# Mamba selective scan gated by a quantised feed-forward branch, with residual

A Trainium2 kernel in raw Bass, and a series of changes to it. Each change is traced through the code, then its result is given.

The kernel normalises `x` and feeds it to a Mamba branch and to a block-quantised feed-forward branch, then multiplies the two and adds `x`; here `S` is 512, `B` 4, `NH` 2 and `NS` 16. After a prologue of projections, each state step runs as a pipeline. The tensor engine spreads the B and C rows over 128 partitions into PSUM banks 3, 4 and 5, the scalar engine copies B to `bsb` and writes decays to banks 0 and 1, gpsimd forms `dbu`, the vector engine scans into `hb` and multiplies into `hc`, and the tensor engine sums `hc` in banks 6 and 7. During the first batch the tensor and scalar engines also finish the feed-forward work of batches 2 and 3 through bank 2. Counting semaphores, some started with credits, order every buffer slot and bank.

## The inputs

The reference program's inputs, by name, type and shape:

~~~text
L0_attn_x: float32 [4, 512, 128]
L0_attn_W_in: float32 [128, 512]
L0_attn_conv_w: float32 [256, 1, 4]
L0_attn_conv_b: float32 [256]
L0_attn_W_x: float32 [256, 32]
L0_attn_W_dt: float32 [256, 256]
L0_attn_b_dt: float32 [256]
L0_attn_A_log: float32 [16]
L0_attn_D: float32 [256]
L0_attn_W_out: float32 [256, 128]
L0_ffn_w_fc: float32 [512, 128]
L0_ffn_b_fc: float32 [512]
L0_ffn_w_proj: float32 [128, 512]
L0_ffn_b_proj: float32 [128]
~~~

## The kernel

This version passes the check below.

~~~python
import concourse.bass as bass
from concourse import mybir
from contextlib import ExitStack
def mamba_gated_ffn_kernel(
    nc: bass.Bass,
    x: bass.AP,
    W_in: bass.AP,
    conv_w: bass.AP,
    conv_b: bass.AP,
    W_x: bass.AP,
    W_dt: bass.AP,
    b_dt: bass.AP,
    A_log: bass.AP,
    D: bass.AP,
    W_out: bass.AP,
    w_fc: bass.AP,
    b_fc: bass.AP,
    w_proj: bass.AP,
    b_proj: bass.AP,
    out: bass.AP,
):
    f32 = mybir.dt.float32
    i32 = mybir.dt.int32
    bf16 = mybir.dt.bfloat16
    ALU = mybir.AluOpType
    ACT = mybir.ActivationFunctionType
    AXX = mybir.AxisListType.X
    P = 128
    B, S, DM = x.shape
    DI = W_dt.shape[0]
    NH = DI // P
    NS = A_log.shape[0]
    TAPS = conv_w.shape[2]
    PAD = TAPS - 1
    HID = w_fc.shape[0]
    KC = HID // P
    TB = S // P
    NB = B * TB
    QB = 32
    M_BITS = 3
    MAGIC = 1.5 * 2.0 ** (23 - M_BITS)
    EXP_MASK = 0x7F800000
    SIGN_OFF = 0x7FFFFFFF
    TINY = 2.0 ** -126
    EPS = 1e-5
    SPLIT = 3
    R = 2 * NS
    x_v = x.rearrange("b (k p) m -> b p k m", p=P)
    out_v = out.rearrange("b (k p) m -> b p k m", p=P)
    ctx = ExitStack()
    with ctx:
        def sb(name, shape, dt=f32):
            return ctx.enter_context(nc.sbuf_tensor(name, shape, dt))
        def sem(name):
            return ctx.enter_context(nc.semaphore(name))
        win = sb("win", [P, 2 * DI])
        wk = sb("wk", [P, TAPS, DI])
        taps = sb("taps", [P, NH, TAPS])
        cb = sb("cb", [P, NH])
        wx3 = sb("wx3", [P, NH, SPLIT, R])
        wdt = sb("wdt", [P, NH, DI])
        bdt = sb("bdt", [P, NH])
        alog = sb("alog", [P, NS])
        aexp = sb("aexp", [P, NS])
        aneg = sb("aneg", [P, NS])
        dskip = sb("dskip", [P, NH])
        diagd = sb("diagd", [P, NH, P])
        wout = sb("wout", [P, NH, DM])
        wfc = sb("wfc", [P, KC, DM])
        wpj = sb("wpj", [P, HID])
        wam = sb("wam", [P, 2 * HID // QB])
        wmg = sb("wmg", [P, 2 * HID // QB])
        wq = sb("wq", [P, 2, HID], bf16)
        wqT = sb("wqT", [P, 2, HID], bf16)
        bias = sb("bias", [SPLIT, HID + DM])
        bhi = sb("bhi", [SPLIT, 2, HID + DM], bf16)
        bres = sb("bres", [SPLIT, 2, HID + DM])
        later = sb("later", [SPLIT, 2])
        bsp = sb("bsp", [SPLIT, HID + DM], bf16)
        ones3 = sb("ones3", [SPLIT, P], bf16)
        ident = sb("ident", [P, P])
        identb = sb("identb", [P, P], bf16)
        sel = sb("sel", [SPLIT * R, R, P], bf16)
        xt = sb("xt", [P, NB, DM])
        xn = sb("xn", [P, NB, DM])
        stat = sb("stat", [P, NB, 6])
        mv = sb("mv", [P, NB, 2])
        std = sb("std", [P, NB])
        rstd = sb("rstd", [P, NB])
        eps = sb("eps", [P, 2])
        xam = sb("xam", [P, NB * DM // QB])
        xmg = sb("xmg", [P, NB * DM // QB])
        xqs = sb("xqs", [P, 2, NB, DM], bf16)
        xq, xqT = xqs[:, 0, :, :], xqs[:, 1, :, :]
        xnT = sb("xnT", [P, B * (PAD + S)])
        xnTb = xnT[:, :].rearrange("p (b s) -> p b s", b=B)
        xc = sb("xc", [P, NH, B, S])
        sz = sb("sz", [P, NH, B, S])
        dts = sb("dts", [P, NH, B, S])
        spv = sb("spv", [P, NH, B, S])
        dtu = spv
        bct = sb("bct", [2 * R, S])
        parts = sb("parts", [SPLIT * R, B, S], bf16)
        hf = sb("hf", [P, 2, TB, HID])
        ham = sb("ham", [P, 2, TB * HID // QB])
        hmg = sb("hmg", [P, 2, TB * HID // QB])
        hq = sb("hq", [P, 2, TB, HID], bf16)
        hqT = sb("hqT", [P, TB, KC, P], bf16)
        g = xn
        cw = hq[:, 0, :, :].rearrange("p a c -> p (a c)").bitcast(f32)
        wtmp = hqT[:, :, :, :].rearrange("p a c t -> p (a c t)").bitcast(f32)
        RB, RH, RC = 4, 2, 4
        bsb = sb("bsb", [P, RB, S])
        dbu = sb("dbu", [P, RB, NH * S])
        hb = xnT[:, 0:RH * NH * S].rearrange("p (r s) -> p r s", r=RH)
        hc = hf[:, :, :, :].rearrange("p a t m -> p (a t m)").rearrange("p (r s) -> p r s", r=RC)
        xin = dbu[:, :, :].rearrange("p r s -> p (r s)")[:, 0:(B - 1) * NH * (PAD + S)].rearrange(
            "p (b h s) -> p b h s", b=B - 1, h=NH)
        yg = sb("yg", [P, NH, S])
        ps = ctx.enter_context(nc.psum_tensor("ps", [P, 8, S], f32))
        ld_x = [sem(f"ld_x{b}") for b in range(B)]
        ld_in = sem("ld_in")
        ld_w = sem("ld_w")
        s_id = sem("s_id")
        s_ident = sem("s_ident")
        s_sel = sem("s_sel")
        s_wk = sem("s_wk")
        s_wm = sem("s_wm")
        s_hm = sem("s_hm")
        s_dtu = sem("s_dtu")
        s_dbu = sem("s_dbu")
        s_v = sem("s_v")
        s_var = sem("s_var")
        s_xn = sem("s_xn")
        s_xmg = sem("s_xmg")
        s_xq = sem("s_xq")
        s_wmg = sem("s_wmg")
        s_wq = sem("s_wq")
        s_bsp = sem("s_bsp")
        s_aneg = sem("s_aneg")
        s_diag = sem("s_diag")
        s_pad = sem("s_pad")
        s_conv = sem("s_conv")
        s_parts = sem("s_parts")
        s_abs = sem("s_abs")
        s_dt = sem("s_dt")
        s_hmg = sem("s_hmg")
        s_hq = sem("s_hq")
        s_scan = sem("s_scan")
        s_hc = sem("s_hc")
        s_yfree = sem("s_yfree")
        s_og = sem("s_og")
        s_res = sem("s_res")
        s_std = sem("s_std")
        s_tev = sem("s_tev")
        s_u = sem("s_u")
        s_mev = sem("s_mev")
        s_vev = sem("s_vev")
        s_hi = sem("s_hi")
        s_gev = sem("s_gev")
        s_g = sem("s_g")
        s_aexp = sem("s_aexp")
        s_spe = sem("s_spe")
        s_ln = sem("s_ln")
        s_bsb = sem("s_bsb")
        s_da = sem("s_da")
        s_tps = sem("s_tps")
        s_mps = sem("s_mps")
        s_vps = sem("s_vps")
        s_bcps = sem("s_bcps")
        s_gps = sem("s_gps")
        s_bps = sem("s_bps")
        s_cps = sem("s_cps")
        s_sum = sem("s_sum")
        s_ops = sem("s_ops")
        s_out = sem("s_out")
        T_BANK, M_BANK, BC_BANK, V_BANK, G_BANK = (0, 1), (2, 3, 4), (5, 1, 5, 4), (6, 7), 0
        DA_BANK, BB_BANK, CB_BANK, Y_BANK, O_BANK = 0, 3, (4, 5), 6, 2
        CREDIT_SCAN, CREDIT_B, CREDIT_SUM = NH * RB, RB, NH * RC
        CREDIT_DA = CREDIT_SCAN - NH + 1
        LEAD, LEAD_COPY = 4, 2
        GATE_AT, PROJ_AT, FINAL_AT = 1, 3, 9
        SKIP_AT = 9
        SILU_AT, STEPS_AT = 15, 13
        BACK_AT = 0
        BACK_LAG = 4
        T_W, T_XQ = B, B + 2
        M_STEPS = ["in0", "in1", "in2", "in3", "fc0", "fc1", "fc2", "fc3"]
        V_STEPS = ["dt0", "dt1", "dt2", "hq0", "dt3", "hq1", "hq2", "hq3"]
        BACK = 2
        BACK_STEPS = [(b, j) for b in range(BACK, B) for j in range(NH + 1)]
        M_SLOTS, V_SLOTS = 2 * NH, NH
        assert M_SLOTS == TB and V_SLOTS == TB * KC // 8
        def in_part(b, i):
            return (i + NH) % M_SLOTS if b == 0 else i
        def m_slot(step, j):
            return M_SLOTS * M_STEPS.index(step) + j
        def v_slot(step, j):
            return V_SLOTS * V_STEPS.index(step) + j
        def conv_done(b, k, j):
            return ((b - 1) * TAPS + k) * NH + j + 1
        def back_step(n):
            k, off = divmod(n - BACK_AT, 2)
            return BACK_STEPS[k] if off == 0 and 0 <= k < len(BACK_STEPS) else None
        def tbank(i):
            return ps[:, T_BANK[i % 2], :]
        def mbank(i):
            return ps[:, M_BANK[i % 3], :]
        def vbank(i):
            return ps[:, V_BANK[i % 2], :]
        def flat(ap):
            return ap.rearrange("p a c -> p (a c)")
        def blocks(ap):
            return ap.rearrange("p (a c) -> p a c", c=QB)
        def spread(ap):
            return ap.unsqueeze(2).broadcast_to([ap.shape[0], ap.shape[1], QB])
        block = ctx.enter_context(nc.Block())
        IN_LOADS = [
            (win[:, :], W_in),
            (cw, conv_w.rearrange("d o k -> o (d k)").broadcast_to([P, DI * TAPS])),
            (cb[:, :], conv_b.rearrange("(h p) -> p h", p=P)),
            (taps[:, :, :], conv_w.rearrange("(h p) o k -> p h (o k)", p=P)),
        ]
        W_LOADS = [
            (wfc[:, :, :], w_fc.rearrange("(c p) k -> p c k", p=P)),
            (wpj[:, :], w_proj),
            (bias[:, 0:HID], b_fc.unsqueeze(0).broadcast_to([SPLIT, HID])),
            (bias[:, HID:HID + DM], b_proj.unsqueeze(0).broadcast_to([SPLIT, DM])),
            (wdt[:, :, :], W_dt.rearrange("(h p) n -> p h n", p=P)),
            (bdt[:, :], b_dt.rearrange("(h p) -> p h", p=P)),
            (alog[:, :], A_log.unsqueeze(0).broadcast_to([P, NS])),
            (dskip[:, :], D.rearrange("(h p) -> p h", p=P)),
            (wout[:, :, :], W_out.rearrange("(h p) n -> p h n", p=P)),
        ] + [(wx3[:, :, k, :], W_x.rearrange("(h p) n -> p h n", p=P)) for k in range(SPLIT)]
        IN_LOADED, LOADED = 16 * len(IN_LOADS), 16 * len(W_LOADS)
        @block.sync
        def _(sp):
            with nc.allow_non_contiguous_dma(reason="per-channel vectors, one element per partition"):
                sp.dma_start(xt[:, 0:TB, :], x_v[0]).then_inc(ld_x[0], 16)
                for dst, src in IN_LOADS:
                    sp.dma_start(dst, src).then_inc(ld_in, 16)
                for b in range(1, B):
                    sp.dma_start(xt[:, b * TB:(b + 1) * TB, :], x_v[b]).then_inc(ld_x[b], 16)
                for dst, src in W_LOADS:
                    sp.dma_start(dst, src).then_inc(ld_w, 16)
            for b in range(B):
                sp.wait_ge(s_res, b + 1)
                sp.dma_start(out_v[b], xt[:, b * TB:(b + 1) * TB, :]).then_inc(s_out, 16)
            sp.wait_ge(s_out, 16 * B)
        @block.gpsimd
        def _(pool):
            pool.memset(ident[:, :], 0.0).then_inc(s_id, 1)
            pool.memset(ones3[:, :], 1.0).then_inc(s_id, 1)
            pool.wait_ge(s_id, 1)
            pool.affine_select(out=ident[:, :], in_=ident[:, :], compare_op=ALU.not_equal, fill=1.0, base=0,
                               pattern=[[-1, P]], channel_multiplier=1).then_inc(s_ident, 1)
            pool.wait_ge(s_ident, 1)
            pool.tensor_copy(identb[:, :], ident[:, :]).then_inc(s_ident, 1)
            pool.wait_ge(ld_in, IN_LOADED)
            pool.tensor_tensor(wk[:, :, :], win[:, 0:DI].unsqueeze(1).broadcast_to([P, TAPS, DI]),
                               cw.rearrange("p (d k) -> p k d", k=TAPS), ALU.mult).then_inc(s_wk, 1)
            pool.wait_ge(s_wmg, 1)
            pool.tensor_tensor(blocks(wtmp[:, 0:HID]), blocks(flat(wfc[:, :, :])), spread(wmg[:, 0:HID // QB]),
                               ALU.add).then_inc(s_wm, 1)
            pool.tensor_tensor(blocks(wtmp[:, HID:2 * HID]), blocks(wpj[:, :]), spread(wmg[:, HID // QB:]),
                               ALU.add).then_inc(s_wm, 1)
            pool.memset(sel[:, :, :], 0.0).then_inc(s_id, 1)
            pool.wait_ge(s_id, 3)
            for k in range(SPLIT):
                pool.affine_select(out=sel[:, :, :], in_=sel[:, :, :], compare_op=ALU.not_equal, fill=1.0,
                                   base=-R * k, pattern=[[-1, R], [0, P]], channel_multiplier=1).then_inc(s_sel, 1)
                pool.wait_ge(s_sel, k + 1)
            for b in range(B):
                pool.wait_ge(s_hmg, b + 1)
                pool.tensor_tensor(blocks(flat(hf[:, b % 2, :, :])), blocks(flat(hf[:, b % 2, :, :])), spread(hmg[:, b % 2, :]),
                                   ALU.add).then_inc(s_hm, 1)
                if b == 0:
                    pool.wait_ge(s_wk, 1)
                if b >= 2:
                    pool.wait_ge(s_vps, v_slot(f"hq{b - 2}", V_SLOTS - 1) + 1)
                pool.wait_ge(s_hm, b + 1)
                pool.tensor_tensor(blocks(flat(hq[:, b % 2, :, :])), blocks(flat(hf[:, b % 2, :, :])),
                                   spread(hmg[:, b % 2, :]), ALU.subtract).then_inc(s_hq, 1)
            def dbu_unit(b, n, unit, ready):
                pool.wait_ge(s_dtu, ready)
                pool.wait_ge(s_bsb, unit)
                pool.tensor_tensor(dbu[:, n % RB, :].rearrange("p (h s) -> p h s", h=NH), dtu[:, :, b, :],
                                   bsb[:, n % RB, :].unsqueeze(1).broadcast_to([P, NH, S]),
                                   ALU.mult).then_inc(s_dbu, 1)
            for n in range(NS):
                dbu_unit(0, n, n + 1, 1)
            with pool.Fori(1, B) as b:
                for n in range(NS):
                    dbu_unit(b, n, pool.snap(pool.to_reg(b * NS + (n + 1))), B)
        @block.scalar
        def _(act):
            act.wait_ge(s_pad, 2)
            act.activation(eps[:, 1:2], eps[:, 0:1], ACT.Sqrt).then_inc(s_std, 1)
            def deviation(b):
                act.wait_ge(s_var, b + 1)
                act.activation(std[:, b * TB:(b + 1) * TB], mv[:, b * TB:(b + 1) * TB, 1], ACT.Sqrt,
                               bias=eps[:, 0:1]).then_inc(s_std, 1)
            def t_out(i, dst, src):
                act.wait_ge(s_tps, i + 1)
                act.activation(dst, src, ACT.Copy).then_inc(s_tev, 1)
            def x_out(b):
                t_out(b, xnTb[:, b, PAD:PAD + S], tbank(b))
            def silus(b):
                for at in range(2 * NH):
                    i, j = m_slot(f"in{b}", at), in_part(b, at)
                    act.wait_ge(s_mps, i + 1)
                    if j < NH and b >= 1:
                        act.activation(xin[:, b - 1, j, PAD:PAD + S], mbank(i), ACT.Copy).then_inc(s_mev, 1)
                    elif j < NH:
                        act.activation(xc[:, j, b, :], mbank(i), ACT.Silu, bias=cb[:, j:j + 1]).then_inc(s_mev, 1)
                    else:
                        act.activation(sz[:, j - NH, b, :], mbank(i), ACT.Silu).then_inc(s_mev, 1)
            def conv_silu(b):
                for j in range(NH):
                    act.wait_ge(s_conv, conv_done(b, TAPS - 1, j))
                    act.activation(xc[:, j, b, :], xc[:, j, b, :], ACT.Silu, bias=cb[:, j:j + 1]).then_inc(s_u, 1)
            def gelus(b):
                if b >= 2:
                    act.wait_ge(s_hq, b - 1)
                for j in range(TB):
                    i = m_slot(f"fc{b}", j)
                    act.wait_ge(s_mps, i + 1)
                    act.activation(hf[:, b % 2, j, :], mbank(i), ACT.Gelu).then_inc(s_mev, 1)
            def hq_out(b, j):
                i = v_slot(f"hq{b}", j)
                src = vbank(i) if b < BACK else ps[:, O_BANK, :]
                act.wait_ge(s_vps, i + 1)
                act.activation(hqT[:, 2 * j:2 * j + 2, :, :],
                               src.bitcast(bf16).rearrange("p (a c t) -> p a c t", a=2, c=KC),
                               ACT.Copy).then_inc(s_vev, 1)
            def g_out(b):
                act.wait_ge(s_gps, b + 1)
                act.activation(g[:, b * TB:(b + 1) * TB, :],
                               ps[:, G_BANK if b < BACK else O_BANK, :].rearrange("p (a c) -> p a c", c=DM),
                               ACT.Copy).then_inc(s_gev, 1)
            def bc_out(b):
                act.wait_ge(s_bcps, b + 1)
                act.activation(parts[:, b, :], ps[0:SPLIT * R, BC_BANK[b], :], ACT.Copy).then_inc(s_hi, 1)
            def dt_out(b):
                for j in range(NH):
                    i = v_slot(f"dt{b}", j)
                    act.wait_ge(s_vps, i + 1)
                    act.activation(spv[:, j, b, :], vbank(i), ACT.Identity, bias=bdt[:, j:j + 1]).then_inc(s_vev, 1)
            def sp_exp(b):
                act.wait_ge(s_abs, b + 1)
                act.activation(dts[:, :, b, :], dts[:, :, b, :], ACT.Exp, scale=-1.0).then_inc(s_spe, 1)
            def sp_ln(b):
                act.wait_ge(s_spe, b + 1)
                act.activation(dts[:, :, b, :], dts[:, :, b, :], ACT.Ln, bias=1.0).then_inc(s_ln, 1)
            def silu_ffn():
                act.wait_ge(s_gev, B)
                act.activation(g[:, :, :], g[:, :, :], ACT.Silu).then_inc(s_g, 1)
            def b_copy(unit, n):
                act.wait_ge(s_bps, unit + 1)
                act.activation(bsb[:, n % RB, :], ps[:, BB_BANK, :], ACT.Copy).then_inc(s_bsb, 1)
            deviation(0)
            x_out(0)
            deviation(1)
            x_out(1)
            deviation(2)
            deviation(3)
            act.wait_ge(ld_in, IN_LOADED)
            silus(0)
            x_out(2)
            silus(1)
            x_out(3)
            silus(2)
            silus(3)
            for k in range(2):
                t_out(T_W + k, wqT[:, k, :], tbank(T_W + k).bitcast(bf16)[:, 0:HID])
            for b in range(B):
                t_out(T_XQ + b, xqT[:, b * TB:(b + 1) * TB, :],
                      tbank(T_XQ + b).bitcast(bf16)[:, 0:S].rearrange("p (a c) -> p a c", c=P))
            conv_silu(1)
            gelus(0)
            gelus(1)
            act.wait_ge(ld_w, LOADED)
            dt_out(0)
            bc_out(0)
            conv_silu(2)
            conv_silu(3)
            dt_out(1)
            gelus(2)
            dt_out(2)
            gelus(3)
            for j in range(V_SLOTS):
                hq_out(0, j)
            bc_out(1)
            dt_out(3)
            act.activation(aexp[:, :], alog[:, :], ACT.Exp).then_inc(s_aexp, 1)
            sp_exp(0)
            g_out(0)
            sp_exp(1)
            sp_exp(2)
            for j in range(V_SLOTS):
                hq_out(1, j)
            sp_exp(3)
            sp_ln(0)
            bc_out(2)
            g_out(1)
            sp_ln(1)
            b_copy(0, 0)
            sp_ln(2)
            bc_out(3)
            b_copy(1, 1)
            sp_ln(3)
            def batch(b, last, reg):
                for n in range(NS):
                    ahead = n + LEAD_COPY
                    if not (reg or last) and back_step(n - BACK_LAG):
                        batch_of, j = back_step(n - BACK_LAG)
                        if j < V_SLOTS:
                            hq_out(batch_of, j)
                        else:
                            g_out(batch_of)
                    if n == SILU_AT and not (reg or last):
                        silu_ffn()
                    if ahead < NS or not last:
                        b_copy(b * NS + ahead, ahead)
                    for j in range(NH):
                        seen = b * (NH * NS) + (NH * n + j + CREDIT_DA)
                        if reg:
                            seen = act.snap(act.to_reg(seen))
                        act.wait_ge(s_aneg, 1)
                        act.wait_ge(s_scan, seen)
                        act.activation(ps[:, DA_BANK + j, 1:S], dts[:, j, b, 1:S], ACT.Exp,
                                       scale=aneg[:, n:n + 1]).then_inc(s_da, 1)
            act.wait_ge(s_dt, 1)
            batch(0, False, False)
            act.wait_ge(s_dt, B)
            with act.Fori(1, B - 1) as b:
                batch(b, False, True)
            batch(B - 1, True, False)
        @block.vector
        def _(v):
            chain = [0]
            def link(ins):
                chain[0] += 1
                ins.then_inc(s_v, 1)
            def linked():
                v.wait_ge(s_v, chain[0])
            v.memset(xnTb[:, :, 0:PAD], 0.0).then_inc(s_pad, 1)
            v.memset(xin[:, :, :, 0:PAD], 0.0)
            v.memset(eps[:, 0:1], EPS).then_inc(s_pad, 1)
            def stats(b):
                v.wait_ge(ld_x[b], 16)
                for k in range(b * TB, (b + 1) * TB):
                    link(v.bn_stats(stat[:, k, :], xt[:, k, :]))
                linked()
                for k in range(b * TB, (b + 1) * TB):
                    last = v.bn_aggr(mv[:, k, :], stat[:, k, :])
                last.then_inc(s_var, 1)
            def normalise(b):
                v.wait_ge(s_std, b + 2)
                link(v.reciprocal(rstd[:, b * TB:(b + 1) * TB], std[:, b * TB:(b + 1) * TB]))
                v.wait_ge(s_var, b + 1)
                linked()
                for k in range(b * TB, (b + 1) * TB):
                    v.tensor_scalar(xn[:, k, :], xt[:, k, :], mv[:, k, 0:1], rstd[:, k:k + 1],
                                    ALU.subtract, ALU.mult).then_inc(s_xn, 1)
            for b in range(B):
                stats(b)
                normalise(b)
            def exponent(am, mg, done):
                link(v.tensor_scalar(am.bitcast(i32), am.bitcast(i32), EXP_MASK, None, ALU.bitwise_and))
                linked()
                v.tensor_scalar(mg, am, TINY, MAGIC, ALU.max, ALU.mult).then_inc(done, 1)
            v.wait_ge(ld_w, LOADED)
            link(v.tensor_reduce(wam[:, 0:HID // QB], blocks(flat(wfc[:, :, :])), AXX, ALU.max,
                                 apply_absolute_value=True))
            link(v.tensor_reduce(wam[:, HID // QB:], blocks(wpj[:, :]), AXX, ALU.max, apply_absolute_value=True))
            linked()
            exponent(wam[:, :], wmg[:, :], s_wmg)
            v.wait_ge(s_xn, NB)
            link(v.tensor_reduce(xam[:, :], blocks(flat(xn[:, :, :])), AXX, ALU.max, apply_absolute_value=True))
            linked()
            exponent(xam[:, :], xmg[:, :], s_xmg)
            v.wait_ge(s_xmg, 1)
            link(v.tensor_tensor(blocks(flat(hf[:, 0, :, :])), blocks(flat(xn[:, :, :])), spread(xmg[:, :]), ALU.add))
            linked()
            v.tensor_tensor(blocks(flat(xq)), blocks(flat(hf[:, 0, :, :])), spread(xmg[:, :]), ALU.subtract).then_inc(s_xq, 1)
            v.wait_ge(s_wm, 2)
            v.wait_ge(s_wmg, 1)
            for k in range(2):
                v.tensor_tensor(blocks(wq[:, k, :]), blocks(wtmp[:, k * HID:(k + 1) * HID]),
                                spread(wmg[:, k * (HID // QB):(k + 1) * (HID // QB)]),
                                ALU.subtract).then_inc(s_wq, 1)
            v.wait_ge(s_ident, 1)
            link(v.tensor_scalar(later[:, 0:1], ident[0:SPLIT, 0:1], 1.0, None, ALU.subtract))
            link(v.tensor_scalar(later[:, 1:2], ident[0:SPLIT, 2:3], -1.0, None, ALU.mult))
            res = bias
            for k in range(SPLIT - 1):
                link(v.tensor_copy(bhi[:, k, :], res[:, :] if k == 0 else res))
                linked()
                link(v.scalar_tensor_tensor(bres[:, k, :], bhi[:, k, :], later[:, k:k + 1],
                                            res[:, :] if k == 0 else res, ALU.mult, ALU.add))
                linked()
                res = bres[:, k, :]
            v.tensor_copy(bsp[:, :], res).then_inc(s_bsp, 1)
            def conv(b):
                for k in range(TAPS):
                    for j in range(NH):
                        src = xin[:, b - 1, j, k:k + S]
                        if k == 0:
                            v.wait_ge(s_mev, m_slot(f"in{b}", j) + 1)
                            ins = v.tensor_scalar(xc[:, j, b, :], src, taps[:, j, 0:1], None, ALU.mult)
                        else:
                            v.wait_ge(s_conv, conv_done(b, k - 1, j))
                            ins = v.scalar_tensor_tensor(xc[:, j, b, :], src, taps[:, j, k:k + 1], xc[:, j, b, :],
                                                         ALU.mult, ALU.add)
                        ins.then_inc(s_conv, 1)
            for k in range(NH):
                diag = v.tensor_scalar(diagd[:, k, :], ident[:, :], dskip[:, k:k + 1], None, ALU.mult)
            diag.then_inc(s_diag, 1)
            def hidden_exponents(b):
                v.wait_ge(s_mev, m_slot(f"fc{b}", TB - 1) + 1)
                link(v.tensor_reduce(ham[:, b % 2, :], blocks(flat(hf[:, b % 2, :, :])), AXX, ALU.max,
                                     apply_absolute_value=True))
                if b >= 2:
                    v.wait_ge(s_hq, b - 1)
                linked()
                exponent(ham[:, b % 2, :], hmg[:, b % 2, :], s_hmg)
            def split(b):
                v.wait_ge(s_hi, b + 1)
                link(v.tensor_tensor(bct[:, :], ps[0:2 * R, BC_BANK[b], :], parts[0:2 * R, b, :], ALU.subtract))
                linked()
                link(v.tensor_copy(parts[0:2 * R, b, :], bct[:, :]))
                linked()
                link(v.tensor_tensor(bct[0:R, :], bct[0:R, :], parts[0:R, b, :], ALU.subtract))
                linked()
                v.tensor_copy(parts[0:R, b, :], bct[0:R, :]).then_inc(s_parts, 1)
            def magnitude(b):
                v.wait_ge(s_vev, v_slot(f"dt{b}", NH - 1) + 1)
                v.tensor_scalar(dts[:, :, b, :].bitcast(i32), spv[:, :, b, :].bitcast(i32), SIGN_OFF, None,
                                ALU.bitwise_and).then_inc(s_abs, 1)
            def time_steps(b):
                v.wait_ge(s_ln, b + 1)
                v.scalar_tensor_tensor(dts[:, :, b, :], spv[:, :, b, :], 0.0, dts[:, :, b, :],
                                       ALU.max, ALU.add).then_inc(s_dt, 1)
                v.wait_ge(s_dt, b + 1)
                v.tensor_tensor(dtu[:, :, b, :], dts[:, :, b, :], xc[:, :, b, :], ALU.mult).then_inc(s_dtu, 1)
            conv(1)
            conv(2)
            hidden_exponents(0)
            conv(3)
            hidden_exponents(1)
            magnitude(0)
            split(0)
            magnitude(1)
            hidden_exponents(2)
            magnitude(2)
            hidden_exponents(3)
            v.wait_ge(s_parts, 1)
            split(1)
            magnitude(3)
            v.wait_ge(s_aexp, 1)
            v.tensor_scalar(aneg[:, :], aexp[:, :], -1.0, None, ALU.mult).then_inc(s_aneg, 1)
            time_steps(0)
            v.wait_ge(s_parts, 2)
            split(2)
            v.wait_ge(s_gev, BACK)
            v.wait_ge(s_parts, 2)
            v.memset(ps[:, DA_BANK:DA_BANK + NH, 0:1], 0.0).then_inc(s_scan, CREDIT_SCAN)
            v.memset(yg[:, 0, 0:1], 0.0).then_inc(s_dbu, CREDIT_B)
            v.memset(yg[:, 0, 1:2], 0.0).then_inc(s_yfree, NH)
            v.memset(yg[:, 0, 2:3], 0.0).then_inc(s_sum, CREDIT_SUM)
            v.wait_ge(s_parts, B - 1)
            split(B - 1)
            v.wait_ge(s_mev, M_SLOTS * len(M_STEPS))
            def scan(b, n, j):
                if j == 0:
                    v.wait_ge(s_dbu, b * NS + n + 1 + CREDIT_B)
                v.wait_ge(s_da, b * (NH * NS) + NH * n + j + 1)
                v.tensor_tensor_scan(hb[:, n % RH, j * S:(j + 1) * S], ps[:, DA_BANK + j, :],
                                     dbu[:, n % RB, j * S:(j + 1) * S],
                                     0.0, ALU.mult, ALU.add).then_inc(s_scan, 1)
            def product(b, n):
                v.wait_ge(s_cps, b * NS + n + 1)
                v.wait_ge(s_scan, b * (NH * NS) + NH * (n + 1) + CREDIT_SCAN)
                v.wait_ge(s_sum, b * (NH * NS) + NH * (n + 1))
                v.tensor_tensor(hc[:, n % RC, :].rearrange("p (h s) -> p h s", h=NH),
                                hb[:, n % RH, :].rearrange("p (h s) -> p h s", h=NH),
                                ps[:, CB_BANK[n % 2], :].unsqueeze(1).broadcast_to([P, NH, S]),
                                ALU.mult).then_inc(s_hc, 1)
            def gate(b):
                v.wait_ge(s_sum, (b + 1) * (NH * NS) + CREDIT_SUM)
                for j in range(NH):
                    v.tensor_tensor(yg[:, j, :], sz[:, j, b, :], ps[:, Y_BANK + j, :], ALU.mult).then_inc(s_yfree, 1)
            def final(b):
                v.wait_ge(s_g, 1)
                v.wait_ge(s_ops, b * TB + TB)
                gb, xb = g[:, bass.ds(b * TB, TB), :], xt[:, bass.ds(b * TB, TB), :]
                v.tensor_tensor(gb, gb, ps[:, O_BANK, :].rearrange("p (a c) -> p a c", c=DM),
                                ALU.mult).then_inc(s_og, 1)
                v.wait_ge(s_og, b + 1)
                v.tensor_tensor(xb, xb, gb, ALU.add).then_inc(s_res, 1)
            def batch(b, first):
                for n in range(NS):
                    if n >= RH or not first:
                        v.wait_ge(s_hc, b * NS + (n - RH) + 1)
                    for j in range(NH):
                        scan(b, n, j)
                    if n >= 1:
                        product(b, n - 1)
                    elif not first:
                        product(b - 1, NS - 1)
                    if first and n == 0:
                        time_steps(1)
                    if first and n == STEPS_AT:
                        for later_batch in range(2, B):
                            time_steps(later_batch)
                    if n == GATE_AT and not first:
                        gate(b - 1)
                    if n == FINAL_AT and not first:
                        final(b - 1)
            batch(0, True)
            with v.Fori(1, B) as b:
                batch(b, False)
            product(B - 1, NS - 1)
            gate(B - 1)
            final(B - 1)
        @block.tensor
        def _(pe):
            def x_turn(b):
                pe.wait_ge(s_xn, TB * (b + 1))
                if b >= 2:
                    pe.wait_ge(s_tev, b - 1)
                for k in range(TB):
                    mm = pe.transpose(tbank(b)[:, k * P:(k + 1) * P], xn[:, b * TB + k, :], ident[:, :])
                mm.then_inc(s_tps, 1)
            def m_free(i):
                if i >= len(M_BANK):
                    pe.wait_ge(s_mev, i - len(M_BANK) + 1)
            def v_free(i):
                if i >= len(V_BANK):
                    pe.wait_ge(s_vev, i - len(V_BANK) + 1)
            def in_proj(b):
                pe.wait_ge(s_tev, b + 1)
                for at in range(2 * NH):
                    i, j = m_slot(f"in{b}", at), in_part(b, at)
                    m_free(i)
                    if j < NH and b == 0:
                        if j == 0:
                            pe.wait_ge(s_wk, 1)
                        for k in range(TAPS):
                            mm = pe.matmul(mbank(i), wk[:, k, j * P:(j + 1) * P], xnTb[:, b, k:k + S],
                                           start=(k == 0), stop=(k == TAPS - 1))
                    else:
                        mm = pe.matmul(mbank(i), win[:, j * P:(j + 1) * P], xnTb[:, b, PAD:PAD + S],
                                       start=True, stop=True)
                    mm.then_inc(s_mps, 1)
            def turn(i, srcs):
                pe.wait_ge(s_tev, i - 1)
                dst = tbank(i).bitcast(bf16)
                for k, src in enumerate(srcs):
                    mm = pe.transpose(dst[:, k * P:(k + 1) * P], src, identb[:, :])
                mm.then_inc(s_tps, 1)
            def fc(b):
                pe.wait_ge(s_tev, T_XQ + b + 1)
                for j in range(TB):
                    i = m_slot(f"fc{b}", j)
                    m_free(i)
                    pe.matmul(mbank(i), ones3[:, :], bsp[:, 0:HID], start=True, stop=False)
                    pe.matmul(mbank(i), xqT[:, b * TB + j, :], wqT[:, 0, :], start=False,
                              stop=True).then_inc(s_mps, 1)
            def hq_turn(b, j):
                pe.wait_ge(s_hq, b + 1)
                i = v_slot(f"hq{b}", j)
                if b < BACK:
                    v_free(i)
                    dst = vbank(i).bitcast(bf16)
                else:
                    pe.wait_ge(s_vev, i)
                    pe.wait_ge(s_gev, b)
                    dst = ps[:, O_BANK, :].bitcast(bf16)
                for a in range(2):
                    for c in range(KC):
                        o = (a * KC + c) * P
                        mm = pe.transpose(dst[:, o:o + P], hq[:, b % 2, 2 * j + a, c * P:(c + 1) * P], identb[:, :])
                mm.then_inc(s_vps, 1)
            def proj(b):
                pe.wait_ge(s_vev, v_slot(f"hq{b}", V_SLOTS - 1) + 1)
                if b >= 1:
                    pe.wait_ge(s_gev, b)
                else:
                    pe.wait_ge(s_tev, T_XQ + B)
                for t in range(TB):
                    dst = ps[:, G_BANK if b < BACK else O_BANK, t * DM:(t + 1) * DM]
                    pe.matmul(dst, ones3[:, :], bsp[:, HID:HID + DM], start=True, stop=False)
                    for c in range(KC):
                        mm = pe.matmul(dst, hqT[:, t, c, :], wqT[:, 1, c * P:(c + 1) * P],
                                       start=False, stop=(c == KC - 1))
                mm.then_inc(s_gps, 1)
            def u_ready(b):
                if b >= 1:
                    pe.wait_ge(s_u, NH * b)
                else:
                    pe.wait_ge(s_mev, m_slot(f"in{b}", 2 * NH - 1) + 1)
            def bc(b):
                u_ready(b)
                if b >= 2:
                    pe.wait_ge(s_parts, b - 1)
                for k in range(NH):
                    mm = pe.matmul(ps[0:SPLIT * R, BC_BANK[b], :], wx3[:, k, :, :].rearrange("p a r -> p (a r)"),
                                   xc[:, k, b, :], start=(k == 0), stop=(k == NH - 1))
                mm.then_inc(s_bcps, 1)
            def dt(b):
                u_ready(b)
                for j in range(NH):
                    i = v_slot(f"dt{b}", j)
                    v_free(i)
                    for k in range(NH):
                        mm = pe.matmul(vbank(i), wdt[:, k, j * P:(j + 1) * P], xc[:, k, b, :],
                                       start=(k == 0), stop=(k == NH - 1))
                    mm.then_inc(s_vps, 1)
            def spread_b(b, n):
                pe.matmul(ps[:, BB_BANK, :], sel[:, n, :], parts[:, b, :], start=True, stop=True).then_inc(s_bps, 1)
            pe.wait_ge(s_ident, 2)
            x_turn(0)
            x_turn(1)
            pe.wait_ge(ld_in, IN_LOADED)
            in_proj(0)
            x_turn(2)
            in_proj(1)
            x_turn(3)
            in_proj(2)
            in_proj(3)
            for k in range(2):
                pe.wait_ge(s_wq, k + 1)
                turn(T_W + k, [wq[:, k, c * P:(c + 1) * P] for c in range(KC)])
            pe.wait_ge(s_xq, 1)
            for b in range(B):
                turn(T_XQ + b, [xq[:, b * TB + k, :] for k in range(TB)])
            pe.wait_ge(s_bsp, 1)
            pe.wait_ge(s_id, 2)
            fc(0)
            fc(1)
            dt(0)
            bc(0)
            dt(1)
            fc(2)
            dt(2)
            fc(3)
            for j in range(V_SLOTS):
                hq_turn(0, j)
            bc(1)
            dt(3)
            proj(0)
            for j in range(V_SLOTS):
                hq_turn(1, j)
            bc(2)
            proj(1)
            pe.wait_ge(s_mev, M_SLOTS * len(M_STEPS))
            pe.wait_ge(s_parts, 1)
            pe.wait_ge(s_sel, SPLIT)
            spread_b(0, 0)
            bc(3)
            pe.wait_ge(s_bsb, 1)
            spread_b(0, 1)
            def spread_c(b, n):
                pe.matmul(ps[:, CB_BANK[n % 2], :], sel[:, NS + n, :], parts[:, b, :],
                          start=True, stop=True).then_inc(s_cps, 1)
            def skip(b, j):
                pe.matmul(ps[:, Y_BANK + j, :], diagd[:, j, :], xc[:, j, b, :], start=False, stop=False,
                          skip_group_check=True)
            def add_up(n, j):
                pe.matmul(ps[:, Y_BANK + j, :], ident[:, :], hc[:, n % RC, j * S:(j + 1) * S],
                          start=(n == 0), stop=(n == NS - 1), skip_group_check=True).then_inc(s_sum, 1)
            def out_proj(b, t):
                pe.wait_ge(s_yfree, (b + 2) * NH)
                for k in range(NH):
                    mm = pe.matmul(ps[:, O_BANK, t * DM:(t + 1) * DM], yg[:, k, t * P:(t + 1) * P],
                                   wout[:, k, :], start=(k == 0), stop=(k == NH - 1))
                mm.then_inc(s_ops, 1)
            def batch(b, last, first=False):
                for n in range(NS):
                    ahead = n + len(CB_BANK)
                    if ahead < NS or not last:
                        pe.wait_ge(s_hc, b * NS + (n + 1))
                        spread_c(b + ahead // NS, ahead % NS)
                    ahead = n + LEAD
                    if ahead < NS or not last:
                        pe.wait_ge(s_bsb, b * NS + ahead)
                        spread_b(b + ahead // NS, ahead % NS)
                    if n == 0:
                        pe.wait_ge(s_yfree, (b + 1) * NH)
                    for j in range(NH):
                        pe.wait_ge(s_hc, b * NS + (n + 1))
                        add_up(n, j)
                    if SKIP_AT <= n < SKIP_AT + NH:
                        skip(b, n - SKIP_AT)
                    if first and back_step(n):
                        batch_of, j = back_step(n)
                        if j < V_SLOTS:
                            hq_turn(batch_of, j)
                        else:
                            proj(batch_of)
                    if PROJ_AT <= n < PROJ_AT + TB and not first:
                        out_proj(b - 1, n - PROJ_AT)
            for n in range(LEAD_COPY, LEAD):
                pe.wait_ge(s_bsb, n)
                spread_b(0, n)
                if n == LEAD_COPY:
                    pe.wait_ge(s_parts, B)
                    for m in range(len(CB_BANK)):
                        spread_c(0, m)
            pe.wait_ge(s_vev, v_slot(f"hq{BACK}", 0))
            pe.wait_ge(s_diag, 1)
            batch(0, False, first=True)
            with pe.Fori(1, B - 1) as b:
                batch(b, False)
            batch(B - 1, True)
            for t in range(TB):
                out_proj(B - 1, t)
_INS = ['L0_attn_x', 'L0_attn_W_in', 'L0_attn_conv_w', 'L0_attn_conv_b', 'L0_attn_W_x', 'L0_attn_W_dt',
        'L0_attn_b_dt', 'L0_attn_A_log', 'L0_attn_D', 'L0_attn_W_out', 'L0_ffn_w_fc', 'L0_ffn_b_fc',
        'L0_ffn_w_proj', 'L0_ffn_b_proj']
_OUTS = [((4, 512, 128), 'float32')]
def kernel(**inputs):
    import numpy as _np
    import concourse.bacc as _bacc
    from concourse import mybir as _mybir
    from concourse.bass_utils import run_bass_kernel_spmd as _run
    nc = _bacc.Bacc("TRN2", target_bir_lowering=False, num_devices=1)
    arrays, args = {}, []
    for name in _INS:
        a = _np.ascontiguousarray(inputs[name])
        arrays[f"in_{name}_dram"] = a
        args.append(nc.dram_tensor(f"in_{name}_dram", a.shape, _mybir.dt.from_np(a.dtype), kind="ExternalInput").ap())
    for i, (shape, dtype) in enumerate(_OUTS):
        dt = _mybir.dt.from_np(_np.dtype(dtype))
        args.append(nc.dram_tensor(f"out_{i}_dram", shape, dt, kind="ExternalOutput").ap())
    mamba_gated_ffn_kernel(nc, *args)
    r = _run(nc, [arrays], core_ids=[0])
    got = tuple(r.results[0][f"out_{i}_dram"] for i in range(len(_OUTS)))
    return got[0]
~~~

## The check

Each version is built for the chip and then run in the instruction-level simulator with its race detector on. The run must end, and the outputs must be finite and agree with the reference within bounds. A version can fail by a data race (a PSUM bank conflict among them), a semaphore race, a deadlock, NaN or inf, wrong values, a read of memory that it has not written, or a refusal by the build. The simulator fills memory that was never written with NaN and refuses most reads of bytes that still belong to an earlier tile.

## Change 1, to the kernel above

~~~diff
--- before.py
+++ after.py
@@ -178,11 +178,11 @@
         DA_BANK, BB_BANK, CB_BANK, Y_BANK, O_BANK = 0, 3, (4, 5), 6, 2
         CREDIT_SCAN, CREDIT_B, CREDIT_SUM = NH * RB, RB, NH * RC
         CREDIT_DA = CREDIT_SCAN - NH + 1
-        LEAD, LEAD_COPY = 4, 2
+        LEAD, LEAD_COPY = 5, 2
         GATE_AT, PROJ_AT, FINAL_AT = 1, 3, 9
         SKIP_AT = 9
         SILU_AT, STEPS_AT = 15, 13
-        BACK_AT = 0
+        BACK_AT = 1
         BACK_LAG = 4
         T_W, T_XQ = B, B + 2
         M_STEPS = ["in0", "in1", "in2", "in3", "fc0", "fc1", "fc2", "fc3"]
@@ -579,14 +579,13 @@
                 v.tensor_tensor_scan(hb[:, n % RH, j * S:(j + 1) * S], ps[:, DA_BANK + j, :],
                                      dbu[:, n % RB, j * S:(j + 1) * S],
                                      0.0, ALU.mult, ALU.add).then_inc(s_scan, 1)
-            def product(b, n):
-                v.wait_ge(s_cps, b * NS + n + 1)
-                v.wait_ge(s_scan, b * (NH * NS) + NH * (n + 1) + CREDIT_SCAN)
-                v.wait_ge(s_sum, b * (NH * NS) + NH * (n + 1))
-                v.tensor_tensor(hc[:, n % RC, :].rearrange("p (h s) -> p h s", h=NH),
-                                hb[:, n % RH, :].rearrange("p (h s) -> p h s", h=NH),
-                                ps[:, CB_BANK[n % 2], :].unsqueeze(1).broadcast_to([P, NH, S]),
-                                ALU.mult).then_inc(s_hc, 1)
+            def product(b, n, j):
+                if j == 0:
+                    v.wait_ge(s_cps, b * NS + n + 1)
+                v.wait_ge(s_scan, b * (NH * NS) + NH * n + j + 1 + CREDIT_SCAN)
+                v.wait_ge(s_sum, b * (NH * NS) + NH * n + j + 1)
+                v.tensor_tensor(hc[:, n % RC, j * S:(j + 1) * S], hb[:, n % RH, j * S:(j + 1) * S],
+                                ps[:, CB_BANK[n % 2], :], ALU.mult).then_inc(s_hc, 1)
             def gate(b):
                 v.wait_ge(s_sum, (b + 1) * (NH * NS) + CREDIT_SUM)
                 for j in range(NH):
@@ -601,14 +600,14 @@
                 v.tensor_tensor(xb, xb, gb, ALU.add).then_inc(s_res, 1)
             def batch(b, first):
                 for n in range(NS):
-                    if n >= RH or not first:
-                        v.wait_ge(s_hc, b * NS + (n - RH) + 1)
                     for j in range(NH):
+                        if n >= RH or not first:
+                            v.wait_ge(s_hc, b * (NH * NS) + NH * (n - RH) + j + 1)
                         scan(b, n, j)
-                    if n >= 1:
-                        product(b, n - 1)
-                    elif not first:
-                        product(b - 1, NS - 1)
+                        if n >= 1:
+                            product(b, n - 1, j)
+                        elif not first:
+                            product(b - 1, NS - 1, j)
                     if first and n == 0:
                         time_steps(1)
                     if first and n == STEPS_AT:
@@ -621,7 +620,8 @@
             batch(0, True)
             with v.Fori(1, B) as b:
                 batch(b, False)
-            product(B - 1, NS - 1)
+            for j in range(NH):
+                product(B - 1, NS - 1, j)
             gate(B - 1)
             final(B - 1)
         @block.tensor
@@ -779,18 +779,18 @@
                 mm.then_inc(s_ops, 1)
             def batch(b, last, first=False):
                 for n in range(NS):
-                    ahead = n + len(CB_BANK)
-                    if ahead < NS or not last:
-                        pe.wait_ge(s_hc, b * NS + (n + 1))
-                        spread_c(b + ahead // NS, ahead % NS)
                     ahead = n + LEAD
                     if ahead < NS or not last:
                         pe.wait_ge(s_bsb, b * NS + ahead)
                         spread_b(b + ahead // NS, ahead % NS)
+                    ahead = n + len(CB_BANK)
+                    if ahead < NS or not last:
+                        pe.wait_ge(s_hc, b * (NH * NS) + NH * (n + 1))
+                        spread_c(b + ahead // NS, ahead % NS)
                     if n == 0:
                         pe.wait_ge(s_yfree, (b + 1) * NH)
                     for j in range(NH):
-                        pe.wait_ge(s_hc, b * NS + (n + 1))
+                        pe.wait_ge(s_hc, b * (NH * NS) + NH * n + j + 1)
                         add_up(n, j)
                     if SKIP_AT <= n < SKIP_AT + NH:
                         skip(b, n - SKIP_AT)
~~~

The change makes `product` work per head with NH `s_hc` increments per step, interleaves it with `scan`, raises `LEAD` to 5, sets `BACK_AT` to 1, and puts `spread_b` before `spread_c`. Two things are to be checked: whether every `s_hc` wait counts the heads that free its `hb`, `hc` or `CB_BANK` operand, and whether the `s_bsb` wait ahead of `spread_c` and `add_up` can always be met.

`product(b, n, j)` adds one to `s_hc`, so head j of step n is count 2n+j+1 of the batch. `scan` refills `hb[:, n % RH, ...]` after `NH * (n - RH) + j + 1`, the product of step n-2 and the same head, which read that half last. `add_up(n, j)` waits for 2n+j+1, the `hc` half it reads. `spread_c` for step n+2 waits for 2(n+1), both reads of `CB_BANK[n % 2]`. The `s_sum` wait, less 8 credits, names `add_up` of step n-4, the last reader of the `hc` half.

Tensor step n asks `s_bsb` for n+5, so for the copy of step n+4 in scalar step n+2, which needs the scan of (n, 1). On the vector queue that scan follows `product` of (n-1, 0), whose `spread_c` left in tensor step n-3.

Back work sits at tensor steps 1 to 11 and scalar steps 5 to 15. Tensor step m needs the eviction opening scalar step m+2, which precedes the copy step m already waited for. `g_out(3)` at step 15 precedes `silu_ffn()`.

Verdict: it passes the check.

Result: the version passed the check.

## Change 2, to the kernel above

~~~diff
--- before.py
+++ after.py
@@ -90,10 +90,10 @@
         eps = sb("eps", [P, 2])
         xam = sb("xam", [P, NB * DM // QB])
         xmg = sb("xmg", [P, NB * DM // QB])
-        xqs = sb("xqs", [P, 2, NB, DM], bf16)
+        turned = sb("turned", [P, B * (PAD + S) + NB * DM])
+        xqs = turned[:, B * (PAD + S):].bitcast(bf16).rearrange("p (a k m) -> p a k m", a=2, k=NB)
         xq, xqT = xqs[:, 0, :, :], xqs[:, 1, :, :]
-        xnT = sb("xnT", [P, B * (PAD + S)])
-        xnTb = xnT[:, :].rearrange("p (b s) -> p b s", b=B)
+        xnTb = turned[:, 0:B * (PAD + S)].rearrange("p (b s) -> p b s", b=B)
         xc = sb("xc", [P, NH, B, S])
         sz = sb("sz", [P, NH, B, S])
         dts = sb("dts", [P, NH, B, S])
@@ -109,10 +109,10 @@
         g = xn
         cw = hq[:, 0, :, :].rearrange("p a c -> p (a c)").bitcast(f32)
         wtmp = hqT[:, :, :, :].rearrange("p a c t -> p (a c t)").bitcast(f32)
-        RB, RH, RC = 4, 2, 4
+        RB, RH, RC = 4, 4, 4
         bsb = sb("bsb", [P, RB, S])
         dbu = sb("dbu", [P, RB, NH * S])
-        hb = xnT[:, 0:RH * NH * S].rearrange("p (r s) -> p r s", r=RH)
+        hb = turned[:, 0:RH * NH * S].rearrange("p (r s) -> p r s", r=RH)
         hc = hf[:, :, :, :].rearrange("p a t m -> p (a t m)").rearrange("p (r s) -> p r s", r=RC)
         xin = dbu[:, :, :].rearrange("p r s -> p (r s)")[:, 0:(B - 1) * NH * (PAD + S)].rearrange(
             "p (b h s) -> p b h s", b=B - 1, h=NH)
@@ -178,7 +178,7 @@
         DA_BANK, BB_BANK, CB_BANK, Y_BANK, O_BANK = 0, 3, (4, 5), 6, 2
         CREDIT_SCAN, CREDIT_B, CREDIT_SUM = NH * RB, RB, NH * RC
         CREDIT_DA = CREDIT_SCAN - NH + 1
-        LEAD, LEAD_COPY = 4, 2
+        LEAD, LEAD_COPY = 5, 2
         GATE_AT, PROJ_AT, FINAL_AT = 1, 3, 9
         SKIP_AT = 9
         SILU_AT, STEPS_AT = 15, 13
@@ -420,9 +420,9 @@
                             g_out(batch_of)
                     if n == SILU_AT and not (reg or last):
                         silu_ffn()
-                    if ahead < NS or not last:
-                        b_copy(b * NS + ahead, ahead)
                     for j in range(NH):
+                        if j == NH - 1 and (ahead < NS or not last):
+                            b_copy(b * NS + ahead, ahead)
                         seen = b * (NH * NS) + (NH * n + j + CREDIT_DA)
                         if reg:
                             seen = act.snap(act.to_reg(seen))
@@ -572,13 +572,19 @@
             v.wait_ge(s_parts, B - 1)
             split(B - 1)
             v.wait_ge(s_mev, M_SLOTS * len(M_STEPS))
-            def scan(b, n, j):
-                if j == 0:
-                    v.wait_ge(s_dbu, b * NS + n + 1 + CREDIT_B)
-                v.wait_ge(s_da, b * (NH * NS) + NH * n + j + 1)
-                v.tensor_tensor_scan(hb[:, n % RH, j * S:(j + 1) * S], ps[:, DA_BANK + j, :],
-                                     dbu[:, n % RB, j * S:(j + 1) * S],
-                                     0.0, ALU.mult, ALU.add).then_inc(s_scan, 1)
+            def scan_counts(b, n):
+                counts = [b * NS + (n - RH + 1), b * NS + (n + 1 + CREDIT_B)] + [
+                    b * (NH * NS) + (NH * n + j + 1) for j in range(NH)]
+                return counts if isinstance(b, int) else [v.snap(v.to_reg(c)) for c in counts]
+            def scans(n, counts, slot_used):
+                if slot_used:
+                    v.wait_ge(s_hc, counts[0])
+                v.wait_ge(s_dbu, counts[1])
+                for j in range(NH):
+                    v.wait_ge(s_da, counts[2 + j])
+                    v.tensor_tensor_scan(hb[:, n % RH, j * S:(j + 1) * S], ps[:, DA_BANK + j, :],
+                                         dbu[:, n % RB, j * S:(j + 1) * S],
+                                         0.0, ALU.mult, ALU.add).then_inc(s_scan, 1)
             def product(b, n):
                 v.wait_ge(s_cps, b * NS + n + 1)
                 v.wait_ge(s_scan, b * (NH * NS) + NH * (n + 1) + CREDIT_SCAN)
@@ -600,11 +606,10 @@
                 v.wait_ge(s_og, b + 1)
                 v.tensor_tensor(xb, xb, gb, ALU.add).then_inc(s_res, 1)
             def batch(b, first):
+                counts = scan_counts(b, 0)
                 for n in range(NS):
-                    if n >= RH or not first:
-                        v.wait_ge(s_hc, b * NS + (n - RH) + 1)
-                    for j in range(NH):
-                        scan(b, n, j)
+                    scans(n, counts, n >= RH or not first)
+                    counts = scan_counts(b, n + 1)
                     if n >= 1:
                         product(b, n - 1)
                     elif not first:
@@ -765,8 +770,9 @@
             def spread_c(b, n):
                 pe.matmul(ps[:, CB_BANK[n % 2], :], sel[:, NS + n, :], parts[:, b, :],
                           start=True, stop=True).then_inc(s_cps, 1)
-            def skip(b, j):
-                pe.matmul(ps[:, Y_BANK + j, :], diagd[:, j, :], xc[:, j, b, :], start=False, stop=False,
+            def skip(b, j, part):
+                t = slice(part * (S // 2), (part + 1) * (S // 2))
+                pe.matmul(ps[:, Y_BANK + j, t], diagd[:, j, :], xc[:, j, b, t], start=False, stop=False,
                           skip_group_check=True)
             def add_up(n, j):
                 pe.matmul(ps[:, Y_BANK + j, :], ident[:, :], hc[:, n % RC, j * S:(j + 1) * S],
@@ -792,8 +798,8 @@
                     for j in range(NH):
                         pe.wait_ge(s_hc, b * NS + (n + 1))
                         add_up(n, j)
-                    if SKIP_AT <= n < SKIP_AT + NH:
-                        skip(b, n - SKIP_AT)
+                    if SKIP_AT <= n < SKIP_AT + 2 * NH:
+                        skip(b, *divmod(n - SKIP_AT, 2))
                     if first and back_step(n):
                         batch_of, j = back_step(n)
                         if j < V_SLOTS:
~~~

The change deepens `hb` to four slots over a shared `turned` buffer, raises `LEAD` to 5, moves `b_copy` between decay heads, precomputes scan counts, and halves `skip`. Two things are to be checked: whether all uses of `xnTb`, `xq` and `xqT` end before `scans` writes `hb` there, and whether `b_copy` overwrites a `bsb` slot only after `dbu_unit` has read it.

`turned` has 2060 + 2048 columns and `hb` takes the first 4096, so its slots lie over `xnTb`, `xq` and `xqT`. `in_proj` reads `xnTb`, `turn` reads `xq`, and `fc` reads `xqT` after `s_tev` shows the turned copy written. The scalar engine evacuates each of the 32 `in_proj` and `fc` outputs with one `s_mev`, and `v.wait_ge(s_mev, M_SLOTS * len(M_STEPS))` asks for 32 before any scan. Those reads are over by then. Reuse waits for `n - RH + 1` products, through step n-4, the slot's last reader.

`b_copy` at step n follows head 0's wait of 2n+7, which past 8 credits is the scan of (n-1, 0). It fills the slot of step n-2, and the scans of n-2 waited `s_dbu` for that step, so `dbu_unit` had read it.

Tensor step n needs the copy of n+4, hence the scan of (n+1, 0), which precedes the `product` of n that `spread_c` already awaited. `skip` adds each half once, in steps 9 to 12, between the first and last `add_up`.

Verdict: it passes the check.

Result: the version passed the check.

## Change 3, to the kernel above

This one passes the check and is taken as given; a later change starts from it.

~~~diff
--- before.py
+++ after.py
@@ -805,7 +805,7 @@
             for n in range(LEAD_COPY, LEAD):
                 pe.wait_ge(s_bsb, n)
                 spread_b(0, n)
-                if n == LEAD_COPY:
+                if n == 2:
                     pe.wait_ge(s_parts, B)
                     for m in range(len(CB_BANK)):
                         spread_c(0, m)
~~~

## Change 4, on top of change 2

~~~diff
--- before.py
+++ after.py
@@ -420,9 +420,9 @@
                             g_out(batch_of)
                     if n == SILU_AT and not (reg or last):
                         silu_ffn()
+                    if ahead < NS or not last:
+                        b_copy(b * NS + ahead, ahead)
                     for j in range(NH):
-                        if j == NH - 1 and (ahead < NS or not last):
-                            b_copy(b * NS + ahead, ahead)
                         seen = b * (NH * NS) + (NH * n + j + CREDIT_DA)
                         if reg:
                             seen = act.snap(act.to_reg(seen))
@@ -770,9 +770,8 @@
             def spread_c(b, n):
                 pe.matmul(ps[:, CB_BANK[n % 2], :], sel[:, NS + n, :], parts[:, b, :],
                           start=True, stop=True).then_inc(s_cps, 1)
-            def skip(b, j, part):
-                t = slice(part * (S // 2), (part + 1) * (S // 2))
-                pe.matmul(ps[:, Y_BANK + j, t], diagd[:, j, :], xc[:, j, b, t], start=False, stop=False,
+            def skip(b, j):
+                pe.matmul(ps[:, Y_BANK + j, :], diagd[:, j, :], xc[:, j, b, :], start=False, stop=False,
                           skip_group_check=True)
             def add_up(n, j):
                 pe.matmul(ps[:, Y_BANK + j, :], ident[:, :], hc[:, n % RC, j * S:(j + 1) * S],
@@ -798,8 +797,8 @@
                     for j in range(NH):
                         pe.wait_ge(s_hc, b * NS + (n + 1))
                         add_up(n, j)
-                    if SKIP_AT <= n < SKIP_AT + 2 * NH:
-                        skip(b, *divmod(n - SKIP_AT, 2))
+                    if SKIP_AT <= n < SKIP_AT + NH:
+                        skip(b, n - SKIP_AT)
                     if first and back_step(n):
                         batch_of, j = back_step(n)
                         if j < V_SLOTS:
~~~

The change puts `b_copy` back ahead of both decay heads and makes `skip` one full-width matmul per head again, keeping the four-slot `hb` and `LEAD` of 5. Two things are to be checked: whether the `s_scan` waits before `b_copy` cover the last read of the `bsb` slot it overwrites, and whether each `skip` accumulates once into `Y_BANK + j` between the first and last `add_up`.

`b_copy` at step n fills slot (n+2) % 4, last holding step n-2, which `dbu_unit` read. The wait ahead of it on the scalar queue is head 1 of step n-1: 2(n-1)+1+7 = 2n+6, or 2n-2 scans past the 8 credits, through (n-2, 1). `scans` waited `s_dbu` at n-2+1+`CREDIT_B` before them, so that read had ended; the first fills of slots 2 and 3 find them unused. `dbu_unit` of n waits for the copy of n, made after the scan of (n-4, 1), the last reader of its own slot.

`skip` runs at steps 9 and 10 with j 0 and 1, over 512 columns, one whole bank each. `add_up(0, j)` has `start=True` and sets the written bits of that bank; `skip` with `start=False` adds to it, and the step 15 sum follows. Matmuls complete in program order, so `gate`'s `s_sum` wait covers it.

With `LEAD` 5, tensor step n needs the copy of n+4, hence the scan of (n, 1), which precedes the `product` of n that `spread_c` already awaited.

Verdict: it passes the check.

Result: the version passed the check.

## Change 5, on top of change 2

~~~diff
--- before.py
+++ after.py
@@ -150,6 +150,9 @@
         s_hc = sem("s_hc")
         s_yfree = sem("s_yfree")
         s_og = sem("s_og")
+        s_last = sem("s_last")
+        s_ogl = sem("s_ogl")
+        s_rest = sem("s_rest")
         s_res = sem("s_res")
         s_std = sem("s_std")
         s_tev = sem("s_tev")
@@ -176,14 +179,15 @@
         s_out = sem("s_out")
         T_BANK, M_BANK, BC_BANK, V_BANK, G_BANK = (0, 1), (2, 3, 4), (5, 1, 5, 4), (6, 7), 0
         DA_BANK, BB_BANK, CB_BANK, Y_BANK, O_BANK = 0, 3, (4, 5), 6, 2
+        LAST_BANK = (O_BANK, CB_BANK[0])
         CREDIT_SCAN, CREDIT_B, CREDIT_SUM = NH * RB, RB, NH * RC
         CREDIT_DA = CREDIT_SCAN - NH + 1
         LEAD, LEAD_COPY = 5, 2
-        GATE_AT, PROJ_AT, FINAL_AT = 1, 3, 9
+        GATE_AT, PROJ_AT, FINAL_AT, ADD_AT = 1, 3, 9, 13
         SKIP_AT = 9
         SILU_AT, STEPS_AT = 15, 13
         BACK_AT = 0
-        BACK_LAG = 4
+        BACK_LAG = 5
         T_W, T_XQ = B, B + 2
         M_STEPS = ["in0", "in1", "in2", "in3", "fc0", "fc1", "fc2", "fc3"]
         V_STEPS = ["dt0", "dt1", "dt2", "hq0", "dt3", "hq1", "hq2", "hq3"]
@@ -243,10 +247,15 @@
                     sp.dma_start(xt[:, b * TB:(b + 1) * TB, :], x_v[b]).then_inc(ld_x[b], 16)
                 for dst, src in W_LOADS:
                     sp.dma_start(dst, src).then_inc(ld_w, 16)
-            for b in range(B):
+            for b in range(B - 1):
                 sp.wait_ge(s_res, b + 1)
                 sp.dma_start(out_v[b], xt[:, b * TB:(b + 1) * TB, :]).then_inc(s_out, 16)
-            sp.wait_ge(s_out, 16 * B)
+            for part in range(2):
+                sp.wait_ge(s_rest, part + 1)
+                k = part * (TB // 2)
+                sp.dma_start(out_v[B - 1][:, k:k + TB // 2, :],
+                             xt[:, (B - 1) * TB + k:(B - 1) * TB + k + TB // 2, :]).then_inc(s_out, 16)
+            sp.wait_ge(s_out, 16 * (B + 1))
         @block.gpsimd
         def _(pool):
             pool.memset(ident[:, :], 0.0).then_inc(s_id, 1)
@@ -292,6 +301,12 @@
             with pool.Fori(1, B) as b:
                 for n in range(NS):
                     dbu_unit(b, n, pool.snap(pool.to_reg(b * NS + (n + 1))), B)
+                    if n == ADD_AT:
+                        last_og = pool.snap(pool.to_reg(b))
+                        rows = bass.ds((b - 1) * TB, TB)
+                        pool.wait_ge(s_sel, SPLIT)
+                        pool.wait_ge(s_og, last_og)
+                        pool.tensor_tensor(xt[:, rows, :], xt[:, rows, :], g[:, rows, :], ALU.add).then_inc(s_res, 1)
         @block.scalar
         def _(act):
             act.wait_ge(s_pad, 2)
@@ -600,11 +615,30 @@
             def final(b):
                 v.wait_ge(s_g, 1)
                 v.wait_ge(s_ops, b * TB + TB)
-                gb, xb = g[:, bass.ds(b * TB, TB), :], xt[:, bass.ds(b * TB, TB), :]
+                gb = g[:, bass.ds(b * TB, TB), :]
                 v.tensor_tensor(gb, gb, ps[:, O_BANK, :].rearrange("p (a c) -> p a c", c=DM),
                                 ALU.mult).then_inc(s_og, 1)
-                v.wait_ge(s_og, b + 1)
-                v.tensor_tensor(xb, xb, gb, ALU.add).then_inc(s_res, 1)
+            def finish():
+                n, b = NS - 1, B - 1
+                v.wait_ge(s_cps, B * NS)
+                v.wait_ge(s_scan, B * NH * NS + CREDIT_SCAN)
+                v.wait_ge(s_sum, B * NH * NS)
+                for j in range(NH):
+                    v.tensor_tensor(hc[:, n % RC, j * S:(j + 1) * S], hb[:, n % RH, j * S:(j + 1) * S],
+                                    ps[:, CB_BANK[n % 2], :], ALU.mult).then_inc(s_last, 1)
+                for j in range(NH):
+                    v.wait_ge(s_sum, B * NH * NS + CREDIT_SUM - (NH - 1 - j))
+                    v.tensor_tensor(yg[:, j, :], sz[:, j, b, :], ps[:, Y_BANK + j, :], ALU.mult).then_inc(s_yfree, 1)
+                rows = [slice(b * TB + part * (TB // 2), b * TB + (part + 1) * (TB // 2)) for part in range(2)]
+                for part in range(2):
+                    v.wait_ge(s_ops, b * TB + (part + 1) * (TB // 2))
+                    v.tensor_tensor(g[:, rows[part], :], g[:, rows[part], :],
+                                    ps[:, LAST_BANK[part], 0:S // 2].rearrange("p (a c) -> p a c", c=DM),
+                                    ALU.mult).then_inc(s_ogl, 1)
+                for part in range(2):
+                    v.wait_ge(s_ogl, part + 1)
+                    v.tensor_tensor(xt[:, rows[part], :], xt[:, rows[part], :], g[:, rows[part], :],
+                                    ALU.add).then_inc(s_rest, 1)
             def batch(b, first):
                 counts = scan_counts(b, 0)
                 for n in range(NS):
@@ -626,9 +660,7 @@
             batch(0, True)
             with v.Fori(1, B) as b:
                 batch(b, False)
-            product(B - 1, NS - 1)
-            gate(B - 1)
-            final(B - 1)
+            finish()
         @block.tensor
         def _(pe):
             def x_turn(b):
@@ -796,7 +828,10 @@
                     if n == 0:
                         pe.wait_ge(s_yfree, (b + 1) * NH)
                     for j in range(NH):
-                        pe.wait_ge(s_hc, b * NS + (n + 1))
+                        if last and n == NS - 1:
+                            pe.wait_ge(s_last, j + 1)
+                        else:
+                            pe.wait_ge(s_hc, b * NS + (n + 1))
                         add_up(n, j)
                     if SKIP_AT <= n < SKIP_AT + 2 * NH:
                         skip(b, *divmod(n - SKIP_AT, 2))
@@ -821,8 +856,12 @@
             with pe.Fori(1, B - 1) as b:
                 batch(b, False)
             batch(B - 1, True)
+            pe.wait_ge(s_yfree, (B + 1) * NH)
             for t in range(TB):
-                out_proj(B - 1, t)
+                for k in range(NH):
+                    mm = pe.matmul(ps[:, LAST_BANK[t // 2], (t % 2) * DM:(t % 2 + 1) * DM],
+                                   yg[:, k, t * P:(t + 1) * P], wout[:, k, :], start=(k == 0), stop=(k == NH - 1))
+                mm.then_inc(s_ops, 1)
 _INS = ['L0_attn_x', 'L0_attn_W_in', 'L0_attn_conv_w', 'L0_attn_conv_b', 'L0_attn_W_x', 'L0_attn_W_dt',
         'L0_attn_b_dt', 'L0_attn_A_log', 'L0_attn_D', 'L0_attn_W_out', 'L0_ffn_w_fc', 'L0_ffn_b_fc',
         'L0_ffn_w_proj', 'L0_ffn_b_proj']
~~~

The change moves the residual add of the first B - 1 batches to gpsimd, gives the last batch a split `finish` with two output DMAs, and sets `BACK_LAG` to 5. Two things are to be checked: whether the gpsimd wait on `s_og` at `ADD_AT` orders its `g` reads without a cyclic wait, and whether `CB_BANK[0]` is free when the last projection writes it.

`final(b - 1)` writes `g` at vector step 9 of batch b and raises `s_og` to b; gpsimd waits for b after `dbu_unit` 13 and then reads those rows. `final` needs `out_proj` from tensor steps 3 to 6, and the scans before it need `dbu` through step 9, issued ahead of the gpsimd wait. That wait holds back `dbu_unit` 14 and later units, all used after `final`, so no circle forms. `s_res` reaches 3 for three stores; `s_rest` serves two more, and 5 × 16 matches `s_out`.

Bank 4 takes even steps. Its last reader is the step 14 product of batch 3, `s_hc` 63, which the tensor engine awaits before `add_up` of 14. `finish` reads bank 5 for step 15. `s_yfree` at 10 is 2 credits, 6 from three gates and 2 from `finish`, after `final(2)` read bank 2, so both banks are free. `s_ops` at 14 and 16 releases each half.

`BACK_LAG` 5 puts `g_out(3)` at step 15, ahead of `silu_ffn()`. Tensor step m awaits the eviction opening scalar step m+3, which needs scans through m+1 and `spread_b` of m+4 from tensor step m-1.

Verdict: it passes the check.

Result: the version passed the check.

## Change 6, on top of change 1

~~~diff
--- before.py
+++ after.py
@@ -178,7 +178,7 @@
         DA_BANK, BB_BANK, CB_BANK, Y_BANK, O_BANK = 0, 3, (4, 5), 6, 2
         CREDIT_SCAN, CREDIT_B, CREDIT_SUM = NH * RB, RB, NH * RC
         CREDIT_DA = CREDIT_SCAN - NH + 1
-        LEAD, LEAD_COPY = 5, 2
+        LEAD, LEAD_COPY = 4, 2
         GATE_AT, PROJ_AT, FINAL_AT = 1, 3, 9
         SKIP_AT = 9
         SILU_AT, STEPS_AT = 15, 13
~~~

The change sets `LEAD` from 5 to 4 and leaves the per-head products, the matmul order and `BACK_AT` of 1 in place. Two things are to be checked: whether the prologue and `batch` together issue `spread_b` exactly once per step in order, and whether each `b_copy` in the first batch can get its `s_bps` count while `hq_out` and `g_out` wait on the tensor engine.

The tensor queue has `spread_b(0, 0)` and `spread_b(0, 1)` written out, `range(LEAD_COPY, LEAD)` gives 2 and 3, and batch step n issues n+4. In the first batch that is 4 to 19, with 16 to 19 carried by `ahead // NS` to steps 0 to 3 of the next; the last batch stops at `ahead < NS`. Each step occurs once, in rising order, all but the first behind `s_bsb` at its own index, so bank 3 has been copied before it is rewritten.

Scalar step n copies step n+2, whose matmul belongs to tensor step n-2. That step waits for the copy made at scalar step n-1 and follows tensor step n-3, whose last `product` runs in vector step n-2. Back work sits at tensor steps 1 to 11 and scalar steps 5 to 15, every second one. Tensor step m awaits the eviction opening scalar step m+2; reaching it takes `spread_b` of m+3, from tensor step m-1, and scans through step m, which need no later tensor work. `g_out(3)` at step 15 precedes `silu_ffn()` and its wait for four.

Verdict: it passes the check.

Result: the version passed the check.

## Change 7, on top of change 3

~~~diff
--- before.py
+++ after.py
@@ -178,7 +178,7 @@
         DA_BANK, BB_BANK, CB_BANK, Y_BANK, O_BANK = 0, 3, (4, 5), 6, 2
         CREDIT_SCAN, CREDIT_B, CREDIT_SUM = NH * RB, RB, NH * RC
         CREDIT_DA = CREDIT_SCAN - NH + 1
-        LEAD, LEAD_COPY = 4, 2
+        LEAD, LEAD_COPY = 4, 1
         GATE_AT, PROJ_AT, FINAL_AT = 1, 3, 9
         SKIP_AT = 9
         SILU_AT, STEPS_AT = 15, 13
~~~

The change sets `LEAD_COPY` from 2 to 1, which shifts the `b_copy` index in the scalar engine's `batch` and the start of the tensor engine's prologue loop. Two things are to be checked: whether each step has exactly one `spread_b` and one `b_copy` beside the calls written out earlier, and whether `s_bps` and `s_bsb` keep reads and writes of `BB_BANK` apart.

The scalar queue holds `b_copy(0, 0)` and `b_copy(1, 1)` before `batch`; with `LEAD_COPY` 1, step 0 has `ahead` 1 and copies step 1 again. The tensor queue holds `spread_b(0, 0)` and `spread_b(0, 1)`; `range(LEAD_COPY, LEAD)` is now 1, 2, 3, and its first pass issues `spread_b(0, 1)` again. Step 1 therefore has two matmuls and two copies, while `n == 2` still issues `spread_c` once.

A matmul into `BB_BANK` must follow the copy of the previous contents. The third one waits only for `s_bsb` at 1, which `b_copy(0, 0)` supplies. `b_copy(1, 1)` waits for `s_bps` at 2, the second matmul, and reads bank 3. No wait places the third matmul after that read or the read after it, so both engines can be in bank 3 together; the Trainium skill, "PSUM — Partial Sum Buffer", says the hardware does not arbitrate this.

A second fault follows: `dbu_unit` for step 2 waits for `s_bsb` at 3, which the repeated copy of step 1 supplies before slot 2 is filled. The bank conflict lies in the prologue, so it comes first.

Verdict: it fails with a data race.

Result: the version failed with a data race.

~~~text
PsumBankConflict: PSUM bank conflict (core 0): Activation READ(ps) and the earlier PE WRITE(ps) both use PSUM bank 3, partitions 0-31, and nothing orders them: the earlier instruction is PE instruction #193 and engine Activation is only synchronized with PE instructions through #192. Two engines may not access one 2048-byte PSUM bank within the same 32-partition quadrant at the same time, reads included and whether or not their bytes overlap (here partitions 0-127 on PE and 0-127 on Activation): the bank is one single-ported RAM per partition and the hardware does not arbitrate. On trn2 the NEFF runs to completion and NRT reports TRAINIUM_NC_ERROR_TYPE_PSUM_COLLISION (NRT_EXEC_COMPLETED_WITH_ERR, code 1004), a colliding read can return corrupted data and a colliding Activation or DVE write is mostly dropped; measured for every pairing of a PE write, an Activation read or write and a DVE read or write in one block, clean across quadrants and across banks. Order the two with a semaphore wait, or put them on different banks. (neuron-cc's scheduler fences such pairs, in a pass concourse does not run; Tile serializes the accesses to each PSUM bank.)
[cut]
~~~
